# A change to a kernel

A Trainium2 kernel in raw Bass. Each change is traced through the code before it is run; then its result is given, and at the end why.

## The inputs

From the reference program:

~~~python
kernel_name = 'mk_gnn_preln_d4_gnn_r16_8eb32e'
~~~

The reference program's inputs, by name, type and shape:

~~~text
x: float32 [3125, 256]
src: int32 [103125]
dst: int32 [103125]
edge_type_64: int32 [103125]
edge_type_8: int32 [103125]
node_type_4: int32 [3125]
L0_gnn_k_linears: float32 [4, 256, 256]
L0_gnn_q_linears: float32 [4, 256, 256]
L0_gnn_v_linears: float32 [4, 256, 256]
L0_gnn_a_linears: float32 [4, 256, 256]
L0_gnn_relation_att: float32 [8, 4, 64, 64]
L0_gnn_relation_msg: float32 [8, 4, 64, 64]
L0_gnn_relation_pri: float32 [8, 4]
L0_gnn_skip: float32 [4]
L1_gnn_weight: float32 [256, 256]
L1_gnn_attn_l: float32 [4, 64]
L1_gnn_attn_r: float32 [4, 64]
L2_gnn_W_gc: float32 [256, 256]
L2_gnn_b_gc: float32 [256]
L2_gnn_W_res: float32 [256, 256]
L2_gnn_b_res: float32 [256]
L2_gnn_Wg: float32 [256, 64]
L2_gnn_bg: float32 [64]
L2_gnn_w1: float32 [64, 256, 512]
L2_gnn_b1: float32 [64, 512]
L2_gnn_w2: float32 [64, 512, 256]
L2_gnn_b2: float32 [64, 256]
L2_gnn_gamma: float32 [256]
L2_gnn_beta: float32 [256]
L3_gnn_query_emb: float32 [256]
L3_gnn_Wq: float32 [256, 256]
L3_gnn_bq: float32 [256]
L3_gnn_Wk: float32 [256, 256]
L3_gnn_bk: float32 [256]
L3_gnn_Wv: float32 [256, 256]
L3_gnn_bv: float32 [256]
L3_gnn_rel_w: float32 [64, 64]
L3_gnn_Wo: float32 [256, 256]
L3_gnn_bo: float32 [256]
L3_gnn_gamma: float32 [256]
L3_gnn_beta: float32 [256]
~~~

## The kernel

This version passes the check below. Parts that the changes do not touch are left out, as marked.

~~~python
import concourse.bass as bass
from concourse import mybir
from contextlib import ExitStack, contextmanager
F32, BF16, I32, U32 = mybir.dt.float32, mybir.dt.bfloat16, mybir.dt.int32, mybir.dt.uint32
ALU, ACT, AX = mybir.AluOpType, mybir.ActivationFunctionType, mybir.AxisListType
P = 128
N, E, D = 3125, 103125, 256
H, DK = 4, 64
NT, R8, R64 = 4, 8, 64
NB = -(-N // P)
NBP = NB + 1
NP = NBP * P
G = 4
# ... lines 14 to 17 left out
BI = 4
NBT = NI // BI
QS = 4
# ... lines 21 to 31 left out
class Stage:
    def __init__(self, nc, name):
        self.nc, self.name, self.ctx, self.sems = nc, name, ExitStack(), []
    def sb(self, name, shape, dt=F32):
        return self.ctx.enter_context(self.nc.sbuf_tensor(f"{self.name}_{name}", shape, dt))
    def ps(self, name, shape, dt=F32):
        return self.ctx.enter_context(self.nc.psum_tensor(f"{self.name}_{name}", shape, dt))
    def sem(self, name):
        s = self.nc.alloc_semaphore(f"{self.name}_{name}")
        self.sems.append(s)
        return s
    def sems_of(self, name, k):
        return [self.sem(f"{name}{i}") for i in range(k)]
# ... lines 45 to 55 left out
def rows(t, start, count=P):
    return t[bass.ds(start, count), :]
# ... lines 58 to 91 left out
def layer0_nodes(nc, A, T, K):
    with Stage(nc, "l0n") as S:
# ... lines 94 to 163 left out
        x_in, x_used = S.sems_of("x_in", 2), S.sems_of("x_used", 2)
        var_ready, root_ready = S.sems_of("var_ready", 2), S.sems_of("root_ready", 2)
        h_ready, t_ps, turned_in = S.sems_of("h_ready", 2), S.sems_of("t_ps", 2), S.sem("turned_in")
        typ_in = S.sem("typ_in")
        hT_ready, qkv_ps, kv_ready = (S.sem(k) for k in ("hT_ready", "qkv_ps", "kv_ready"))
        q_split, turn = S.sems_of("q_split", 2), S.sem("turn")
        big_ps, big_out, tab_ready, tab_out = S.sem("big_ps"), S.sem("big_out"), S.sems_of("tab_ready", 2), S.sems_of("tab_out", 2)
# ... lines 171 to 174 left out
        x0_in, rec_in, stored, itf_in, mask_built, sig_done = (S.sem(k) for k in ("x0_in", "rec_in", "stored", "itf_in", "mask_built", "sig_done"))
# ... lines 176 to 183 left out
        def _(sp):
            def load_types(i, count=2 * P):
                at_least(sp, hT_ready, i)
                r = snap(sp, i * (2 * P))
                sp.dma_start(typ[:, :, :].rearrange("p u n -> p (u n)")[:, 0:count],
                             A["node_type_4"].rearrange("(o n) -> o n", o=1)[:, bass.ds(r, count)].to_broadcast([P, count])).then_inc(typ_in, 16)
# ... lines 190 to 208 left out
            def step(i, more, last=False):
# ... lines 210 to 212 left out
                for u in range(2):
# ... lines 214 to 216 left out
                    sp.sem_inc(turn, 1)
# ... lines 218 to 241 left out
        def _(pool):
# ... lines 243 to 269 left out
            for i in range(NI):
                e0 = pool.value_load(K["items"][0:1, 0, i:i + 1], min_val=0, max_val=E)
                pool.dma_start(K["recs"][:, i, :, :].rearrange("p g c -> p (g c)"),
                               T["rec"][bass.ds(e0, EW), :].rearrange("(p g) c -> p (g c)", g=G)).then_inc(recs_in, 16)
            pool.wait_ge(recs_in, 16 * (NI + 1))
        @block.vector
        def _(dve):
# ... lines 277 to 307 left out
            def block_counts():
# ... lines 309 to 313 left out
                dve.sem_inc(cnt_built, 1)
# ... lines 315 to 355 left out
            def item_rows():
# ... lines 357 to 372 left out
                dve.tensor_scalar(K["items"][0:1, 3, :], K["items"][0:1, 2, :], QS - 1, None, ALU.bitwise_and)
# ... lines 374 to 384 left out
            def onehots(k):
                at_least(dve, oh_used, k)
                c0 = snap(dve, k * (HS * HG))
                for c in range(HS):
                    for out, w, v in ((ohl, P, lof), (ohh, NBP, hif)):
                        last = dve.tensor_tensor(out[c].rearrange("p (g k) -> p g k", g=HG), K["iota"][0:EC, 0:w].unsqueeze(1).to_broadcast([EC, HG, w]),
                                                 v[:, bass.ds(c0 + c * HG, HG)].unsqueeze(2).to_broadcast([EC, HG, w]), ALU.is_equal)
                last.then_inc(oh_built, 1)
            def normal(i):
                for u in range(2):
# ... lines 395 to 397 left out
                    dve.sem_inc(h_ready[u], 1)
                    dve.sem_inc(x_used[u], 1)
# ... lines 400 to 407 left out
            def split(i):
                for u in range(2):
                    at_least(dve, tab_out[u], snap(dve, i * 32))
                    dve.wait_ge(kv_ready, snap(dve, i + 1))
# ... lines 412 to 442 left out
        def _(pe):
# ... lines 444 to 457 left out
            def step(i, more):
# ... lines 459 to 473 left out
                pe.wait_ge(kv_ready, n)
# ... lines 475 to 482 left out
            def block_offsets():
                pe.wait_ge(cnt_built, 1)
                pe.matmul(pOff[:, 0:1], cnt[:, 0:NBP], ones[0:EC, :], start=True, stop=True)
                pe.matmul(pOff[:, 1:2], cnt[:, 1:NBP + 1], ones[0:EC, :], start=True, stop=True).then_inc(off_ps, 1)
            def item_starts():
                pe.wait_ge(nit_built, 1)
                pe.matmul(pOff[:, 2:3], lower[:, :], nit[:, :], start=True, stop=True).then_inc(ist_ps, 1)
            def item_sums():
                pe.wait_ge(val_built, 1)
                for j in range(2):
                    last = pe.matmul(pVal[j], ones[0:NBP, :], val[:, j, :], start=True, stop=True)
                last.then_inc(val_ps, 1)
            def degrees(k):
                pe.wait_ge(oh_built, snap(pe, k + 1))
                for c in range(HS):
                    for g in range(HG):
                        last = pe.matmul(pDeg, ohl[c][:, g * P:(g + 1) * P], ohh[c][:, g * NBP:(g + 1) * NBP], start=False, stop=False)
                last.then_inc(oh_used, 1)
            turn_rows(0)
            pe.wait_ge(types_real, 1)
            pe.transpose(pOff_t, ntr[:, :], K["ident"][0:NB, 0:NB]).then_inc(types_ps, 1)
            pe.wait_ge(w_in, 48)
            step(0, True)
            block_offsets()
            item_starts()
            step(1, True)
            item_sums()
            pe.wait_ge(rows_built, 1)
            pe.matmul(pDeg, zb[:, :], zb[:, 0:NBP], start=True, stop=False)
            with pe.Fori(FIRST, STEPS - 1) as i:
                step(snap(pe, i + 0), True)
                degrees(snap(pe, i - FIRST))
            step(STEPS - 1, False)
            degrees(HK // HS - 1)
            pe.matmul(pDeg, zb[:, :], zb[:, 0:NBP], start=False, stop=True).then_inc(deg_ps, 1)
        @block.scalar
        def _(act):
            def roots(i):
                for u in range(2):
                    root(nc, act, mv[:, u, :], K["eps"], var_ready[u], root_ready[u], snap(act, i + 1))
            def turned(i):
                at_least(act, hT_ready, i)
                for u in range(2):
                    act.wait_ge(t_ps[u], snap(act, i + 1))
                    act.activation(hR[:, :, u, :], pT[u][:, 0:2, :], ACT.Relu).then_inc(turned_in, 1)
            def step(i, more):
                n = snap(act, i + 1)
                if more:
                    roots(n)
                for u in range(2):
                    at_least(act, q_split[u], i)
                act.wait_ge(qkv_ps, n)
                act.activation(qs[:, :, :].rearrange("p u n -> p (u n)"), pQ[:, :], ACT.Copy)
                act.activation(kv[:, :, :, :], pKV[:, :, :, :], ACT.Copy).then_inc(kv_ready, 1)
                if more:
                    turned(n)
                for u in range(2):
                    at_least(act, tab_out[u], snap(act, i * 32))
                    for c in range(8):
                        k, hd = c // 4, c % 4
                        act.wait_ge(big_ps, snap(act, i * 16 + (u * 8 + c + 1)))
                        act.activation(tab[:, u, :, k, hd * DK:(hd + 1) * DK], pB[c % 2][:, :, :], ACT.Copy).then_inc(big_out, 1)
                    act.wait_ge(big_out, snap(act, i * 16 + (u * 8 + 8)))
                    act.sem_inc(tab_ready[u], 1)
            act.dma_start(skip[:, :], A["L0_gnn_skip"].rearrange("(o t) -> o t", o=1).to_broadcast([P, NT])).then_inc(skip_in, 16)
            act.wait_ge(blank, 1)
            act.dma_start(nty[0:NB - 1, :], A["node_type_4"][0:(NB - 1) * P].rearrange("(b p) -> b p", p=P)).then_inc(nodes_in, 16)
            act.dma_start(nty[NB - 1:NB, 0:N - (NB - 1) * P], A["node_type_4"][(NB - 1) * P:N].rearrange("(o p) -> o p", o=1)).then_inc(nodes_in, 16)
            for t, a in ((src, A["src"]), (dst, A["dst"]), (t8, A["edge_type_8"]), (t64, A["edge_type_64"])):
                act.dma_start(t[:, :], a.rearrange("(p t) -> p t", p=EC)).then_inc(edges_in, 16)
            act.wait_ge(skip_in, 16)
            act.activation(sig[:, :], skip[:, :], ACT.Sigmoid).then_inc(sig_done, 1)
            act.wait_ge(consts, 1)
            roots(0)
            turned(0)
            run_ahead(act, STEPS, step)
            act.wait_ge(deg_clip, 1)
            act.activation(dego[:, :], dego[:, :], ACT.Sqrt).then_inc(deg_root, 1)
def attention_items(nc, name, table, ridx, q, agg, T, K, rel=None):
    with Stage(nc, name) as S:
# ... lines 563 to 573 stand in the diff
        fl = S.sb("fl", [BI * G * H, P], BF16)
        flT = S.sb("flT", [P, BI * G, 2, H], BF16)
        crow = S.sb("crow", [1, BI * G, 2, H], BF16)
        oneb = S.sb("oneb", [1, P], BF16)
        cand = S.sb("cand", [P, BI, G, H])
        ch = S.sb("ch", [P, H, BI + 1])
        mxb = S.sb("mxb", [P, 2, H, BI + 1], BF16)
        df = S.sb("df", [P, 2, H, BI])
        fac = S.sb("fac", [P, 2, H, BI])
        z = S.sb("z", [P, BI * G * H])
        w = S.sb("w", [P, 2, BI, G, H])
        ohf = S.sb("ohf", [P, 2, G, P])
        vw = S.sb("vw", [P, VS, G, H, HV])
        part = S.sb("part", [P, H, HV])
        acc = S.sb("acc", [P, BI, H, HV])
        pQE = [S.ps(f"pQE{j}", [P, G, D]) for j in range(2)]
        pA = [S.ps(f"pA{j}", [P, 512]) for j in range(2)]
        pC = S.ps("pC", [P, 512])
        pD = S.ps("pD", [P, 512])
        pS = pC[0:BI * G * H, 0:P]
        pM = pC[:, 128:256].rearrange("p (i g k h) -> p i g k h", i=BI, g=G, k=2)
        pSh = pC[:, 256:320].rearrange("p (k h) -> p k h", k=BI * G)
# ... lines 596 to 602 stand in the diff
        sh_ps, z_ready, fac_ready, w_ready, ohf_ready = (S.sem(k) for k in ("sh_ps", "z_ready", "fac_ready", "w_ready", "ohf_ready"))
        vwa_ready, vwd_ready, a_ps, part_done, item_done = (S.sem(k) for k in ("vwa_ready", "vwd_ready", "a_ps", "part_done", "item_done"))
        key_done, ohrT_ready = S.sem("key_done"), S.sem("ohrT_ready")
        if first:
            dT = S.sb("dT", [P, 2, 8, P], BF16)
            dlf = K["dlf"][:, :, :]
            etb = S.sb("etb", [P, NI * G], BF16)
            pidi = S.sb("pidi", [P, 1], I32)
            pT = [pD[:, :].bitcast(BF16).rearrange("p (c k) -> p c k", c=8), pA[0][:, :].bitcast(BF16).rearrange("p (c k) -> p c k", c=8)]
            dlf_done, rows_bf, rows_ps, rows_T, rows_out, pen_in, pen_d, pen_set = (
                S.sem(k) for k in ("dlf_done", "rows_bf", "rows_ps", "rows_T", "rows_out", "pen_in", "pen_d", "pen_set"))
        else:
            relw = S.sb("relw", [R64, 3, DK], BF16)
            erow = S.sb("erow", [R64, BI * G * P], BF16)
            ohrT = S.sb("ohrT", [R64, 2, BI * G, P], BF16)
            erow_in = S.sem("erow_in")
        LAST = NI * G - 7 * P
        block = S.block()
        def live(m):
            return 0 <= m < NBT
        @block.sync
        def _(sp):
            if first:
                sp.wait_ge(rows_T, 1)
                sp.dma_start(T["drow"][0:7 * P, :].rearrange("(c k) p -> k c p", k=P), dT[:, 0, 0:7, :]).then_inc(rows_out, 16)
                sp.dma_start(T["drow"][7 * P:NI * G, :], dT[0:LAST, 0, 7, :]).then_inc(rows_out, 16)
                sp.wait_ge(rows_T, 2)
                sp.dma_start(T["erow"][0:7 * P, :].rearrange("(c k) p -> k c p", k=P), dT[:, 1, 0:7, :]).then_inc(rows_out, 16)
                sp.dma_start(T["erow"][7 * P:NI * G, :], dT[0:LAST, 1, 7, :]).then_inc(rows_out, 16)
                sp.wait_ge(rows_out, 64)
            else:
                sp.dma_start(relw[:, :, :].rearrange("p j d -> p (j d)"), rel[:, :]).then_inc(relw_in, 16)
            def load_rows(m):
                if m >= 2:
                    sp.wait_ge(ohT_ready, m - 1)
                sp.dma_start(drow[:, m % 2, :], T["drow"].rearrange("(o m k) p -> o m (k p)", o=1, m=NBT)[:, m, :].to_broadcast([P, BI * G * P])).then_inc(drow_in[m % 2], 16)
                if not first:
                    if m >= 1:
                        sp.wait_ge(ohrT_ready, m)
# ... lines 642 to 650 stand in the diff
                sp.wait_ge(item_done, n + 1)
                sp.dma_start(agg[bass.ds(b0, P), :], acc[:, n % BI, :, :].rearrange("p h c -> p (h c)"), cond=ends).then_inc(stored[n % BI], 16)
            load_rows(0)
            load_queries(0)
            if first:
                for h in range(H):
                    sp.dma_start(K["pen"][bass.ds(h, BI * G, H), :, 1:P + 1], T["drow"].rearrange("(m k) p -> k m p", k=BI * G)).then_inc(pen_in, 16)
            load_rows(1)
            for n in range(1, NI + 12):
                if n < NI:
                    if n % BI == 0 and n // BI + 1 < NBT:
                        load_rows(n // BI + 1)
                    load_queries(n)
                if n >= 12:
                    store(n - 12)
            for u in range(BI):
                sp.wait_ge(stored[u], 16 * (NI // BI))
        @block.gpsimd
        def _(pool):
            pool.memset(crow[:, :, 0, :], 0.0)
            pool.memset(crow[:, :, 1, :], BIG)
            pool.memset(oneb[:, :], 1.0)
            pool.memset(ch[:, :, 0:1], -BIG)
            pool.memset(acc[:, BI - 1, :, :], 0.0)
            if first:
                pool.memset(K["pen"][:, :, 0:1], -BIG)
                pool.memset(K["pn"][:, :, :, 0:1], -BIG)
                pool.iota(pidi[:, :], pattern=[[0, 1]], base=0, channel_multiplier=1)
            pool.drain().then_inc(consts, 1)
            for n in range(NI):
                if n >= SK:
                    pool.wait_ge(vwa_ready, n - SK + 1)
                    pool.wait_ge(vwd_ready, n - SK + 1)
                for g in range(G):
                    pool.indirect_dma_start(kv[:, n % SK, g, :], None, table[:, :],
                                            bass.IndirectOffsetOnAxis(ap=K["recs"][:, n, g, ridx:ridx + 1], axis=0)).then_inc(kv_ready[n % SK], 16)
        @block.vector
        def _(dve):
            dve.wait_ge(consts, 1)
            if first:
                recf = K["recs"][:, :, :, :].bitcast(F32)
                dve.tensor_tensor(dlf, recf[:, :, :, 2], K["itf"][:, :, 0:1].to_broadcast([P, NI, G]), ALU.subtract).then_inc(dlf_done, 1)
                dve.tensor_copy(etb[:, :], recf[:, :, :, 3].rearrange("p i g -> p (i g)"))
                dve.wait_ge(dlf_done, 1)
                dve.tensor_scalar(K["dlb"][:, :, :], dlf, -1.0, float(P), ALU.max, ALU.min).then_inc(rows_bf, 1)
                dve.tensor_copy(K["pidx"][:, :], pidi[:, :])
                itp = K["itf"][:, :, 2].rearrange("p (m j) -> p m j", j=BI)
                for h in range(H):
                    dve.tensor_copy(K["pn"][:, :, h, 1:BI + 1], itp)
                dve.drain().then_inc(prelude_done, 1)
                dve.wait_ge(prelude_done, 1)
            def onehots(m):
                if m >= 2:
                    dve.wait_ge(ohf_ready, BI * (m - 1))
                    dve.wait_ge(m_ps, m - 1)
                dve.tensor_tensor(oh[:, m % 2, :, :], K["iotab"][:, :].unsqueeze(1).to_broadcast([P, BI * G, P]),
                                  K["dlb"][:, BI * m:BI * m + BI, :].rearrange("p i g -> p (i g)").unsqueeze(2).to_broadcast([P, BI * G, P]),
                                  ALU.is_equal).then_inc(oh_ready, 1)
            def turned_onehots(m):
                dve.wait_ge(drow_in[m % 2], 16 * (m // 2 + 1))
                if m >= 2:
                    dve.wait_ge(qe_ps, BI * (m - 1))
                    dve.wait_ge(sh_ps, m - 1)
                dve.tensor_scalar(ohT[:, m % 2, :, :].rearrange("p k e -> p (k e)"), drow[:, m % 2, :], K["pidx"][:, 0:1], None, ALU.is_equal).then_inc(ohT_ready, 1)
                if not first:
                    dve.wait_ge(erow_in, 16 * (m + 1))
                    dve.tensor_scalar(ohrT[:, m % 2, :, :].rearrange("p k e -> p (k e)"), erow[:, :], K["pidx"][0:R64, 0:1], None, ALU.is_equal).then_inc(ohrT_ready, 1)
            def keys(n):
                dve.wait_ge(kv_ready[n % SK], 16 * G * (n // SK + 1))
                dve.wait_ge(qe_ps, n + 1)
                if not first:
                    key = kv[:, n % SK, :, 0:D].rearrange("p g (h d) -> p g h d", h=H)
                    dve.tensor_tensor(key, key, pR.unsqueeze(2).to_broadcast([P, G, H, DK]), ALU.add).then_inc(key_done, 1)
            def products(n):
                if not first:
                    dve.wait_ge(key_done, n + 1)
                dve.tensor_tensor(prod[:, n % 2, :, :], pQE[n % 2][:, :, :], kv[:, n % SK, :, 0:D], ALU.mult).then_inc(prod_done, 1)
            def scores(n):
                m, j = n // BI, n % BI
                dve.wait_ge(prod_done, n + 1)
                dve.tensor_reduce(sc[:, m % 2, G * H * j:G * H * (j + 1)], prod[:, n % 2, :, :].rearrange("p g (h d) -> p (g h) d", h=H), AX.X, ALU.add).then_inc(sc_ready, 1)
            def run_max(m):
                dve.wait_ge(s_ps, m + 1)
                if first and m == 0:
                    dve.wait_ge(pen_set, 1)
                dve.tensor_tensor_scan(run[:, :], K["pen"][:, m, 0:P], pS, 0.0, ALU.add, ALU.max).then_inc(run_done, 1)
            def run_ends(m):
                dve.wait_ge(run_done, m + 1)
                if m >= 1:
                    dve.wait_ge(fl_ps, m)
                dve.scalar_tensor_tensor(out=fl[:, :], in0=K["pen"][:, m, 1:P + 1], scalar=0.0, in1=run[:, :], op0=ALU.is_lt, op1=ALU.mult).then_inc(fl_ready, 1)
            def candidates(m):
                dve.wait_ge(m_ps, m + 1)
                dve.tensor_copy(cand[:, :, :, :], pM[:, :, :, 1, :])
                dve.drain()
                dve.tensor_tensor(cand[:, :, :, :], pM[:, :, :, 0, :], cand[:, :, :, :], ALU.subtract).then_inc(cand_done, 1)
                if m >= 1:
                    dve.tensor_copy(ch[:, :, 0], mxb[:, (m - 1) % 2, :, BI])
            def block_max(m):
                dve.wait_ge(cand_done, m + 1)
                dve.tensor_reduce(ch[:, :, 1:BI + 1].rearrange("p h i -> p i h"), cand[:, :, :, :].rearrange("p i g h -> p i h g"), AX.X, ALU.max).then_inc(ch_done, 1)
            def node_max(m):
                dve.wait_ge(ch_done, m + 1)
                dve.tensor_tensor_scan(mxb[:, m % 2, :, :].rearrange("p h i -> p (h i)"), K["pn"][:, m, :, :].rearrange("p h i -> p (h i)"),
                                       ch[:, :, :].rearrange("p h i -> p (h i)"), 0.0, ALU.add, ALU.max).then_inc(mx_ready, 1)
            def drop(m):
                dve.wait_ge(mx_ready, m + 1)
                dve.tensor_tensor(df[:, m % 2, :, :], mxb[:, m % 2, :, 0:BI], mxb[:, m % 2, :, 1:BI + 1], ALU.subtract).then_inc(d1_done, 1)
            def drop_new(m):
                dve.wait_ge(d1_done, m + 1)
                dve.scalar_tensor_tensor(out=df[:, m % 2, :, :], in0=K["pn"][:, m, :, 1:BI + 1], scalar=2.0, in1=df[:, m % 2, :, :], op0=ALU.mult, op1=ALU.add).then_inc(df_ready, 1)
            def shifted(m):
                dve.wait_ge(sh_ps, m + 1)
                if m >= 1:
                    dve.wait_ge(w_ready, m)
                dve.tensor_tensor(z[:, :], sc[:, m % 2, :], pSh.rearrange("p k h -> p (k h)"), ALU.subtract).then_inc(z_ready, 1)
            def weigh(n):
                m, j, v = n // BI, n % BI, n % VS
                dve.wait_ge(w_ready, m + 1)
                if n >= VS:
                    dve.wait_ge(a_ps, n - VS + 1)
                dve.tensor_copy(vw[:, v, :, :, DK], w[:, m % 2, j, :, :])
                dve.tensor_tensor(vw[:, v, AW:G, :, 0:DK], kv[:, n % SK, AW:G, D:2 * D].rearrange("p g (h d) -> p g h d", h=H),
                                  w[:, m % 2, j, AW:G, :].unsqueeze(3).to_broadcast([P, G - AW, H, DK]), ALU.mult).then_inc(vwd_ready, 1)
            def rescale(n):
                m, j = n // BI, n % BI
                dve.wait_ge(fac_ready, m + 1)
                if n:
                    dve.wait_ge(item_done, n)
                dve.tensor_tensor(part[:, :, :], acc[:, (n - 1) % BI, :, :], fac[:, m % 2, :, j].unsqueeze(2).to_broadcast([P, H, HV]), ALU.mult).then_inc(part_done, 1)
            def merge(n):
                dve.wait_ge(part_done, n + 1)
                dve.wait_ge(a_ps, n + 1)
                if n >= BI:
                    dve.wait_ge(stored[n % BI], 16 * (n // BI))
                dve.tensor_tensor(acc[:, n % BI, :, :], part[:, :, :], pA[n % 2][:, 0:H * HV].rearrange("p (h c) -> p h c", h=H), ALU.add).then_inc(item_done, 1)
            turned_onehots(0)
            for t in range(-BI, NI + BI):
                m, j = divmod(t, BI)
                n, r, x = t + BI, t - 3, t - 1
                if first and t == -2:
                    dve.wait_ge(pen_in, 16 * H)
                    dve.tensor_tensor(K["pen"][:, :, 1:P], K["pen"][:, :, 1:P], K["pen"][:, :, 2:P + 1], ALU.subtract).then_inc(pen_d, 1)
                    dve.wait_ge(pen_d, 1)
                    dve.tensor_scalar(K["pen"][:, :, 1:P], K["pen"][:, :, 1:P], 0.0, -BIG, ALU.is_lt, ALU.mult)
                    dve.memset(K["pen"][:, :, P:P + 1], -BIG)
                    dve.drain().then_inc(pen_set, 1)
                if live(m) and j == 1:
                    candidates(m)
                    block_max(m)
                if 0 <= r < NI:
                    rescale(r)
                if live(m) and j == 1:
                    node_max(m)
                if n < NI:
                    keys(n)
                    products(n)
                if live(m) and j == 0:
                    run_max(m)
                if live(m) and j == 1:
                    drop(m)
                if 0 <= r < NI:
                    merge(r)
                if live(m) and j == 0:
                    run_ends(m)
                if live(m) and j == 1:
                    shifted(m)
                    drop_new(m)
                if n < NI:
                    scores(n)
                if j == 2 and m + 2 < NBT:
                    turned_onehots(m + 2)
                if j == 3 and m + 1 < NBT:
                    onehots(m + 1)
                if 0 <= x < NI:
                    weigh(x)
        @block.tensor
        def _(pe):
            pe.wait_ge(consts, 1)
            if first:
                pe.wait_ge(rows_bf, 1)
                for c in range(8):
                    k = P if c < 7 else LAST
                    last = pe.transpose(pT[0][0:k, c, :], K["dlb"][:, :, :].rearrange("p i g -> p (i g)")[:, c * P:c * P + k], K["identb"][:, :])
                last.then_inc(rows_ps, 1)
                for c in range(8):
                    k = P if c < 7 else LAST
                    last = pe.transpose(pT[1][0:k, c, :], etb[:, c * P:c * P + k], K["identb"][:, :])
                last.then_inc(rows_ps, 1)
                pe.wait_ge(rows_T, 2)
            else:
                pe.wait_ge(relw_in, 16)
# ... lines 843 to 854 stand in the diff
                        pe.wait_ge(key_done, n)
                    for g in range(G):
                        for i in range(3):
                            last = pe.matmul(pR[:, g, :], ohrT[:, m % 2, G * j + g, :], relw[:, i, :], start=(i == 0), stop=(i == 2))
                last.then_inc(qe_ps, 1)
            def turn_scores(m):
                pe.wait_ge(sc_ready, BI * (m + 1))
                if m >= 1:
                    pe.wait_ge(run_done, m)
                pe.transpose(pS, sc[:, m % 2, :], K["ident"][:, :]).then_inc(s_ps, 1)
            def turn_ends(m):
                pe.wait_ge(fl_ready, m + 1)
                if m >= 1:
                    pe.wait_ge(flT_ready, m)
                pe.transpose(pFL[:, 0, :, :].rearrange("p c h -> p (c h)"), fl[:, :], K["identb"][0:BI * G * H, 0:BI * G * H])
                pe.transpose(pFL[:, 1, :, :].rearrange("p c h -> p (c h)"), K["pen"][:, m, 1:P + 1], K["identb"][0:BI * G * H, 0:BI * G * H]).then_inc(fl_ps, 1)
            def spread(m):
                pe.wait_ge(oh_ready, m + 1)
                if m >= 1:
                    pe.wait_ge(cand_done, m)
                pe.wait_ge(flT_ready, m + 1)
                pe.matmul(pM.rearrange("p i g k h -> p (i g k h)"), oneb[:, :], crow[:, :, :, :].rearrange("p c k h -> p (c k h)"), start=True, stop=False)
                for c in range(BI * G):
                    last = pe.matmul(pM[:, c // G, c % G, :, :].rearrange("p k h -> p (k h)"), oh[:, m % 2, c, :], flT[:, c, :, :].rearrange("p k h -> p (k h)"), start=False, stop=(c == BI * G - 1))
                last.then_inc(m_ps, 1)
            def shift(m):
                pe.wait_ge(mx_ready, m + 1)
                if m >= 1:
                    pe.wait_ge(z_ready, m)
                for c in range(BI * G):
                    last = pe.matmul(pSh[:, c, :], ohT[:, m % 2, c, :], mxb[:, m % 2, :, 1 + c // G], start=True, stop=True)
                last.then_inc(sh_ps, 1)
            def sums(n):
                v = n % VS
                pe.wait_ge(vwa_ready, n + 1)
                pe.wait_ge(vwd_ready, n + 1)
                if n >= 2:
                    pe.wait_ge(item_done, n - 1)
                for g in range(G):
                    last = pe.matmul(pA[n % 2][:, 0:H * HV], ohf[:, n % 2, g, :], vw[:, v, g, :, :].rearrange("p h c -> p (h c)"), start=(g == 0), stop=(g == G - 1))
                last.then_inc(a_ps, 1)
            queries(0)
            for t in range(-BI, NI + BI):
                m, j = divmod(t, BI)
                n = t + BI
                if live(m) and j == 0:
                    turn_scores(m)
                if live(m) and j == 1:
                    shift(m)
                if n + 1 < NI:
                    queries(n + 1)
                if live(m) and j == 0:
                    turn_ends(m)
                    spread(m)
                if 0 <= t - 2 < NI:
                    sums(t - 2)
        @block.scalar
        def _(act):
            if first:
                act.wait_ge(rows_ps, 1)
                act.activation(dT[:, 0, 0:7, :], pT[0][:, 0:7, :], ACT.Copy)
                act.activation(dT[0:LAST, 0, 7, :], pT[0][0:LAST, 7, :], ACT.Copy).then_inc(rows_T, 1)
                act.wait_ge(rows_ps, 2)
                act.activation(dT[:, 1, 0:7, :], pT[1][:, 0:7, :], ACT.Copy)
                act.activation(dT[0:LAST, 1, 7, :], pT[1][0:LAST, 7, :], ACT.Copy).then_inc(rows_T, 1)
            def widen(n):
                m, j = n // BI, n % BI
                act.wait_ge(oh_ready, m + 1)
                if n >= 2:
                    act.wait_ge(a_ps, n - 1)
                act.activation(ohf[:, n % 2, :, :], oh[:, m % 2, G * j:G * j + G, :], ACT.Copy).then_inc(ohf_ready, 1)
            def weigh(n, g0, g1):
                m, j, v = n // BI, n % BI, n % VS
                act.wait_ge(w_ready, m + 1)
                if n >= VS:
                    act.wait_ge(a_ps, n - VS + 1)
                for g in range(g0, g1):
                    for h in range(H):
                        last = act.activation(vw[:, v, g, h, 0:DK], kv[:, n % SK, g, D + h * DK:D + (h + 1) * DK], ACT.Copy, scale=w[:, m % 2, j, g, h:h + 1])
                if g1 == AW:
# ... lines 935 to 961 left out
def layer12_nodes(nc, A, T, K, M):
    WX = D + 2 * H
    with Stage(nc, "l12n") as S:
# ... lines 965 to 999 left out
        x_in, ag_in, g_in = S.sems_of("x_in", NA), S.sems_of("ag_in", NA), S.sems_of("g_in", NG)
        t_ps, aT_ready, o_ps, x1_ready, var_ready, root_ready, h_ready, h_ps, hT_ready, x_ps, tb_ready = (
            S.sem(k) for k in ("t_ps", "aT_ready", "o_ps", "x1_ready", "var_ready", "root_ready", "h_ready", "h_ps", "hT_ready", "x_ps", "tb_ready"))
        tb_out = S.sems_of("tb_out", TB)
        z_ready, e_ready, var2_ready, root2_ready, x2_ready, n_ready, hs_ready, stored = (
            S.sem(k) for k in ("z_ready", "e_ready", "var2_ready", "root2_ready", "x2_ready", "n_ready", "hs_ready", "stored"))
        hs_out = S.sems_of("hs_out", 2)
# ... lines 1007 to 1010 left out
        def _(sp):
# ... lines 1012 to 1021 left out
            for j, (a, b) in enumerate(zip(GT, GT[1:])):
                sp.wait_ge(x2_ready, j + 1)
                sp.dma_start(chunk("x2", a, b), x[:, a:b, :]).then_inc(stored, 16)
                sp.wait_ge(hs_ready, j + 1)
                sp.dma_start(chunk("table2", a, b), hs[:, j % 2, 0:b - a, :]).then_inc(hs_out[j % 2], 16)
            sp.wait_ge(stored, 16 * NG)
# ... lines 1028 to 1030 left out
        def _(pool):
# ... lines 1032 to 1034 left out
            for t in range(NBP):
                j = t // GW
                pool.indirect_dma_start(gd[:, t, :], None, T["table1"][:, :], bass.IndirectOffsetOnAxis(ap=di[:, t:t + 1], axis=0)).then_inc(g_in[j], 16)
                pool.indirect_dma_start(gs[:, t, :], None, T["tablel"][:, :], bass.IndirectOffsetOnAxis(ap=si[:, t:t + 1], axis=0)).then_inc(g_in[j], 16)
# ... lines 1039 to 1182 left out
        def _(act):
# ... lines 1184 to 1186 left out
            with nc.allow_non_contiguous_dma(reason="the ends of the first 3328 edges, once"):
# ... lines 1188 to 1235 left out
def sum_items(nc, name, table, A, T, K, M):
    with Stage(nc, name) as S:
# ... lines 1238 to 1246 left out
        many = lambda k: S.sems_of(k, SL)
# ... lines 1248 to 1253 left out
        def _(pool):
# ... lines 1255 to 1259 left out
            for i in range(NI):
# ... lines 1261 to 1263 left out
                for g in range(G):
                    pool.indirect_dma_start(row[:, s, g, 0:D], None, table[:, :],
                                            bass.IndirectOffsetOnAxis(ap=idx[:, i, g:g + 1], axis=0)).then_inc(row_ready[s], 16)
# ... lines 1267 to 1308 left out
        def _(act):
            for i in range(NI):
# ... lines 1311 to 1315 left out
                last = act.activation(all_agg[:, bass.ds(b, 1), :].rearrange("p b c -> p (b c)"), acc[:, s, :], ACT.Copy)
# ... lines 1317 to 1329 left out
def route(nc, A, T, K, M):
    with Stage(nc, "gate") as S:
# ... lines 1332 to 1348 left out
        before = S.sb("before", [P, P], BF16)
# ... lines 1350 to 1359 left out
        to = S.sb("to", [P, NBP, 2], I32)
# ... lines 1361 to 1384 left out
        def _(pool):
# ... lines 1386 to 1395 left out
            for t in range(NBP):
                for k in range(2):
                    pool.indirect_dma_start(T["xslot"][:, :], bass.IndirectOffsetOnAxis(ap=to[:, t, k:k + 1], axis=0), xx[:, t, :], None).then_inc(sent, 16)
# ... lines 1399 to 1592 left out
def experts(nc, A, T, K):
    with Stage(nc, "exp") as S:
        HC = HID // P
        U = 8
# ... lines 1597 to 1609 left out
        w_in, stored = S.sems_of("w_in", U), S.sems_of("stored", U)
# ... lines 1611 to 1616 left out
        def _(sp):
            sp.wait_ge(zeroed, 1)
            sp.dma_start(T["yslot"][SLOTS:SLOTS + P, :], zero[:, :]).then_inc(dump, 16)
            def load(i, u):
                e = sp.value_load(K["tiles"][0:1, 0, bass.ds(i * U + u, 1)], min_val=0, max_val=EX - 1)
                live = sp.value_load(K["tiles"][0:1, 1, bass.ds(i * U + u, 1)], min_val=0, max_val=1)
                need(sp, y_ready, i - 1, u)
                sp.sem_inc(turn, 1)
                sp.dma_start(w1[:, u, :, :], A["L2_gnn_w1"][bass.ds(e, 1), :, :].rearrange("e (p c) n -> p (e c) n", c=2), cond=live).then_inc(w_in[u], 16)
                sp.dma_start(w2[:, u, :, :], A["L2_gnn_w2"][bass.ds(e, 1), :, :].rearrange("e (c p) n -> p (e c) n", p=P), cond=live).then_inc(w_in[u], 16)
                sp.dma_start(x[:, u, :], rows(T["xslot"], snap(sp, (i * U + u) * P)), cond=live).then_inc(w_in[u], 16)
                sp.dma_start(b1[:, u, :], A["L2_gnn_b1"][bass.ds(e, 1), :].rearrange("e (m p) -> (e m) p", p=P)).then_inc(w_in[u], 16)
                sp.dma_start(b2[:, u, :], A["L2_gnn_b2"][bass.ds(e, 1), :].to_broadcast([P, D]), cond=live).then_inc(w_in[u], 16)
            for u in range(U):
                load(0, u)
            def step(i):
                for u in range(U):
                    r = snap(sp, (i * U + u) * P)
                    need(sp, y_ready, i, u)
                    sp.sem_inc(turn, 1)
                    sp.dma_start(rows(T["yslot"], r), y[:, u, :]).then_inc(stored[u], 16)
# ... lines 1638 to 1644 left out
            for u in range(U):
                sp.wait_ge(stored[u], 16 * (NTILE // U))
# ... lines 1647 to 1650 left out
        def _(pe):
            def turn_rows(i, u):
                pe.wait_ge(w_in[u], snap(pe, (i + 1) * 80))
                need(pe, xT_ready, *((i, u - 2) if u >= 2 else (i - 1, u + U - 2)))
                for c in range(2):
                    pe.transpose(pX[u % 2][:, c, :], x[:, u, bass.ds(c, P, 2)], K["ident"][:, :])
# ... lines 1657 to 1692 left out
        def _(dve):
# ... lines 1694 to 1698 left out
            def result(i, u):
                at_least(dve, stored[u], snap(dve, i * 16))
# ... lines 1701 to 1711 left out
def combine(nc, A, T, K, M):
    with Stage(nc, "comb") as S:
        U = 4
# ... lines 1715 to 1728 left out
        y_in = S.sems_of("y_in", U)
# ... lines 1730 to 1749 left out
        def _(pool):
            for t in range(NBP):
                if t >= U:
                    pool.wait_ge(y_done, t - U + 1)
                for k in range(2):
                    pool.indirect_dma_start(ya[:, t % U, k, :], None, T["yslot"][:, :], bass.IndirectOffsetOnAxis(ap=K["slot"][:, t, k:k + 1], axis=0)).then_inc(y_in[t % U], 16)
        @block.vector
        def _(dve):
            dve.wait_ge(c_in, 32)
            dve.tensor_reduce(va[:, :], K["mask"][:, :, 0, :], AX.X, ALU.add).then_inc(va_ready, 1)
            def first(t):
# ... lines 1761 to 1770 left out
            for t in range(NBP):
                first(t)
# ... lines 1773 to 1823 left out
def layer3_nodes(nc, A, T, K, M):
    with Stage(nc, "l3n") as S:
# ... lines 1826 to 1848 left out
        var_ready, root_ready, hp_ready, h_ready, en_ready, e_ps, eT_ready, q_ps, kv_ready, first_ready, q_split = (
            S.sem(k) for k in ("var_ready", "root_ready", "hp_ready", "h_ready", "en_ready", "e_ps", "eT_ready", "q_ps", "kv_ready", "first_ready", "q_split"))
        q_out, kv_out = S.sems_of("q_out", R), S.sems_of("kv_out", R)
# ... lines 1852 to 1857 left out
        def _(sp):
# ... lines 1859 to 1861 left out
            for t in range(NBP):
                sp.wait_ge(kv_ready, t + 1)
# ... lines 1864 to 1942 left out
        def _(pe):
# ... lines 1944 to 1950 left out
            def projected(t):
                pe.wait_ge(eT_ready, t + 1)
                if t >= 2:
                    pe.wait_ge(kv_ready, t - 1)
# ... lines 1955 to 1969 left out
        def _(act):
# ... lines 1971 to 1982 left out
            def stored(t):
# ... lines 1984 to 1988 left out
                act.activation(kv[:, t % R, :, :].rearrange("p k n -> p (k n)"), pK[t % 2][:, :], ACT.Copy).then_inc(kv_ready, 1)
            rooted(0)
            rooted(1)
            for t in range(NBP + 1):
# ... lines 1993 to 1998 left out
                if t:
                    stored(t - 1)
def output(nc, A, T, K, out):
    with Stage(nc, "fin") as S:
# ... lines 2003 to 2021 left out
        ag_in, v_in, h_in, x_in = (S.sems_of(k, NC) for k in ("ag_in", "v_in", "h_in", "x_in"))
        none_ready, v_masked, x_shifted, a_ready, a_ps, aT_ready, o_ps, o_used, var_ready, root_ready, y_ready, stored = (
            S.sem(k) for k in ("none_ready", "v_masked", "x_shifted", "a_ready", "a_ps", "aT_ready", "o_ps", "o_used", "var_ready", "root_ready", "y_ready", "stored"))
# ... lines 2025 to 2030 left out
        def _(sp):
# ... lines 2032 to 2036 left out
            for j, (c0, c1) in enumerate(zip(CT, CT[1:])):
                sp.wait_ge(y_ready, j + 1)
                full = min(c1, LAST)
                sp.dma_start(out[c0 * P:full * P, :].rearrange("(b p) c -> p b c", p=P), h[:, c0:full, :]).then_inc(stored, 16)
            sp.dma_start(out[LAST * P:N, :], h[0:N - LAST * P, LAST, :]).then_inc(stored, 16)
            sp.wait_ge(stored, 16 * (NC + 1))
# ... lines 2043 to 2159 left out
        sb = lambda name, shape, dt=F32: ctx.enter_context(nc.sbuf_tensor(f"k_{name}", shape, dt))
# ... lines 2161 to 2203 left out
~~~

## The check

Each version is built for the chip and then run in the instruction-level simulator with its race detector on. The run must end, and the outputs must be finite and agree with the reference within bounds. A version can fail by a data race, a semaphore race, a deadlock, NaN or inf, wrong values, a read of memory that it has not written, or a refusal by the build. The simulator fills memory that was never written with NaN and refuses most reads of bytes that still belong to an earlier tile.

## Change 1, to the kernel above

~~~diff
--- before.py
+++ after.py
@@ -563,11 +563,14 @@
         SK = 10
         VS = 3
         first = rel is None
+        QL = 2 * QS if first else QS
+        LEAD = 3
+        QPARTS = 3 if first else 1
         kv = S.sb("kv", [P, SK, G, 2 * D])
         oh = S.sb("oh", [P, 2, BI * G, P], BF16)
         ohT = S.sb("ohT", [P, 2, BI * G, P], BF16)
         drow = S.sb("drow", [P, 2, BI * G * P], BF16)
-        qb = S.sb("qb", [P, QS, 3, D], BF16)
+        qb = S.sb("qb", [P, QL, 3, D], BF16)
         prod = S.sb("prod", [P, 2, G, D])
         sc = S.sb("sc", [P, 2, BI * G * H])
         run = S.sb("run", [BI * G * H, P])
@@ -596,7 +599,7 @@
         pFL = pC[:, 320:384].bitcast(BF16).rearrange("p (k c h) -> p k c h", k=2, c=BI * G)
         pR = pD[:, 0:G * DK].rearrange("p (g d) -> p g d", g=G)
         consts, prelude_done, relw_in = S.sem("consts"), S.sem("prelude_done"), S.sem("relw_in")
-        kv_ready, q_in, drow_in, stored = S.sems_of("kv_ready", SK), S.sems_of("q_in", QS), S.sems_of("drow_in", 2), S.sems_of("stored", BI)
+        kv_ready, q_in, drow_in, stored = S.sems_of("kv_ready", SK), S.sems_of("q_in", QL), S.sems_of("drow_in", 2), S.sems_of("stored", BI)
         oh_ready, ohT_ready, qe_ps, prod_done, sc_ready = (S.sem(k) for k in ("oh_ready", "ohT_ready", "qe_ps", "prod_done", "sc_ready"))
         s_ps, run_done, fl_ready, fl_ps, flT_ready, m_ps = (S.sem(k) for k in ("s_ps", "run_done", "fl_ready", "fl_ps", "flT_ready", "m_ps"))
         cand_done, ch_done, mx_ready, d1_done, df_ready = (S.sem(k) for k in ("cand_done", "ch_done", "mx_ready", "d1_done", "df_ready"))
@@ -642,9 +645,15 @@
                     sp.dma_start(erow[:, :], T["erow"].rearrange("(o m k) p -> o m (k p)", o=1, m=NBT)[:, m, :].to_broadcast([R64, BI * G * P])).then_inc(erow_in, 16)
             def load_queries(n):
                 b0 = sp.value_load(K["items"][0:1, 1, n:n + 1], min_val=0, max_val=NB * P)
-                if n >= QS:
-                    sp.wait_ge(qe_ps, n - QS + 1)
-                sp.dma_start(qb[:, n % QS, :, :].rearrange("p j n -> p (j n)"), q[bass.ds(b0, P), :]).then_inc(q_in[n % QS], 16)
+                if n >= QL:
+                    sp.wait_ge(qe_ps, n - QL + 1)
+                if not first:
+                    sp.dma_start(qb[:, n % QL, :, :].rearrange("p j n -> p (j n)"), q[bass.ds(b0, P), :]).then_inc(q_in[n % QL], 16)
+                    return
+                for i in range(QPARTS):
+                    if n >= QL:
+                        sp.wait_ge(kv_ready[(n - LEAD) % SK], 16 * (G * ((n - LEAD) // SK) + i + 1))
+                    sp.dma_start(qb[:, n % QL, i, :], q[bass.ds(b0, P), i * D:(i + 1) * D]).then_inc(q_in[n % QL], 16)
             def store(n):
                 b0 = sp.value_load(K["items"][0:1, 1, n:n + 1], min_val=0, max_val=NB * P)
                 ends = sp.value_load(K["items"][0:1, 5, n:n + 1], min_val=0, max_val=1)
@@ -843,12 +852,12 @@
             def queries(n):
                 m, j = n // BI, n % BI
                 pe.wait_ge(ohT_ready, m + 1)
-                pe.wait_ge(q_in[n % QS], 16 * (n // QS + 1))
+                pe.wait_ge(q_in[n % QL], 16 * QPARTS * (n // QL + 1))
                 if n >= 2:
                     pe.wait_ge(prod_done, n - 1)
                 for g in range(G):
                     for i in range(3):
-                        last = pe.matmul(pQE[n % 2][:, g, :], ohT[:, m % 2, G * j + g, :], qb[:, n % QS, i, :], start=(i == 0), stop=(i == 2))
+                        last = pe.matmul(pQE[n % 2][:, g, :], ohT[:, m % 2, G * j + g, :], qb[:, n % QL, i, :], start=(i == 0), stop=(i == 2))
                 if not first:
                     pe.wait_ge(ohrT_ready, m + 1)
                     if n >= 1:
~~~

### Trace

1. The hunks in order.
 - Hunk 1 adds `QL` (8 when `first`, otherwise 4), `LEAD = 3` and `QPARTS` (3 or 1), and gives `qb` QL slots.
 - Hunk 2 sizes the semaphore list `q_in` by QL.
 - Hunk 3 rewrites `load_queries`. When `first`, it issues three DMAs of D columns each, every one behind a wait on `kv_ready` for n >= 8. Otherwise it issues the old single DMA.
 - Hunk 4 changes the `queries` wait on `q_in` and its slot index of `qb`.

2. Space for `qb`. It grows in the first stage from 4*3*256*2 = 6144 to 12288 bytes per partition. The stage's buffers are all printed, with HV = 65 read from `vw[..., DK]` and the 0:DK slices, and `kv` at four bytes by the default of `sb`.
 - kv 81920, oh, ohT and drow 24576, qb 12288, prod 8192, sc and run 1024: 128000.
 - fl, flT, crow and oneb 1024, cand 256, ch and mxb 160, df and fac 256, z 256, w 512: 130464.
 - ohf 4096, vw 12480, part 1040, acc 4160: 152240.
 - dT 4096, etb at most 2048 (LAST <= 128 gives NI <= 256), pidi 4: 158388.
 
 The `rel` stage replaces the last three and half of qb by relw 384, erow 4096 and ohrT 8192, which is 158772 bytes. That stage is unchanged and already fits, so the first stage's new total stays below one that is built, if the resident K buffers are the same in both. No fault appears here.

3. The `rel` path. QL = 4 and QPARTS = 1. `load_queries` waits `qe_ps` >= n - 3, issues one DMA and returns. `queries` waits 16 * (n // 4 + 1). Each line reduces to its old form, so the stage with `rel` is untouched.

4. Completion of the new query parts in the first stage. For n = 0 the three DMAs write `qb[:, 0, 0, :]`, `[:, 0, 1, :]` and `[:, 0, 2, :]`, each from `q[bass.ds(b0, P), i * D:(i + 1) * D]`, and raise `q_in[0]` by 48. PE waits 16*3*(0+1) = 48, the full sum. For n = 8 the slot is again 0 and the wait is 96. The DMAs of n = 8 come after `qe_ps` >= 1, which PE raises after its own wait for 48, so no increment of the second round can help fill the first. For n = 9 the slot is 1 and `qe_ps` >= 2. The three DMAs sharing one semaphore are therefore harmless on this side: only the total is waited for. The matmuls read the same [P, 256] slices as before, all three written.

5. Reuse of a `qb` slot. The DMA of n = 8 overwrites slot 0 after `qe_ps` >= 1, which the last matmul of query 0 raises. The Trainium skill's TensorE page has matmuls complete in program order, so every read of slot 0 has ended. In a middle trip, n = 20 takes slot 4 and waits `qe_ps` >= 13, which is query 12, the slot's previous user. That memory order holds.

6. Could the added wait deadlock? For n = 8, SP waits on `kv_ready[5]`. Pool gathers item 5 with no wait, as 5 < SK. For n = 20, SP waits on `kv_ready[7]`, second round, for item 17. Pool issues item 17 after `vwa_ready` and `vwd_ready` >= 8, which is item 7. DVE weighs item 7 at t = 8, after `keys(12)`, and that needs no query past query 12. Queries through 19 were loaded earlier by SP. Stores that SP makes first, such as `store(7)` in trip 19, need `item_done` 8: `merge(7)` runs at t = 10, after keys(14) in the same trip. All of these lie behind query 20, so no cycle closes. In the last trip n = NI - 1 waits on item NI - 4, which is gathered. The counts asked for never exceed 16*G*(round + 1).

7. What does each added wait count? The line is `sp.wait_ge(kv_ready[(n - LEAD) % SK], 16 * (G * ((n - LEAD) // SK) + i + 1))`. For n = 8: slot 5, round 0, thresholds 16, 32 and 48 for i = 0, 1, 2. The producer is
 `for g in range(G): pool.indirect_dma_start(kv[:, n % SK, g, :], ...).then_inc(kv_ready[n % SK], 16)`,
 four gathers issued one after another with no wait between them, all raising `kv_ready[5]`, from 0 to 64. The thresholds 16, 32 and 48 are thus intermediate values while four DMAs are in flight on the same semaphore.

8. Can different increments meet the threshold 16? The Trainium skill's DMA page says that a DMA runs on up to 16 engines that finish independently, each posting +1, and that with two DMAs in flight on one semaphore a wait for the first one's 16 can be met by early completions of the second; it asks for one semaphore per in-flight slot. So 16 may be reached by gather g = 0, or by parts of g = 0 to 3. Pool issue order does not settle it, since the page says DMAs through one engine or queue are not ordered in completion. Is there any wait between the gathers? Between g and g + 1 the Pool loop has none. The wait is ambiguous.

9. Does the ambiguity matter for data? SP reads no `kv` bytes; it only paces the query parts. `keys(n)` on DVE still waits the full 16 * G * (n // SK + 1). So no wrong data follows, only a wait whose satisfying increments are undetermined, which is what a semaphore race check looks for. For n = 13 the slot is 0, round 1, thresholds 80, 96 and 112 out of 128: the same pattern, on every n >= 8.

10. Does the printed code contain such a partial wait elsewhere that would show it is accepted? `kv_ready` is read by DVE at 64 per round, `rows_out` at 64, `pen_in` at 16 * H, `recs_in` at 16 * (NI + 1), `w_in` in `experts` at 80 per round. `erow_in` is waited at 16 * (m + 1), but SP waits `ohrT_ready` >= m before issuing the next, so only one is in flight. `drow_in` and `stored` are split per slot. All the printed waits are for complete groups, so none shows a partial wait accepted.

11. Weighing. Memory, space, counts of `q_in` and progress close. The one standing fault is the partial wait on `kv_ready`, first met at n = 8 in the first attention stage, present whatever the schedule because the four gathers are unordered. The forecast is a semaphore race. The remaining doubt is whether the detector treats Pool's gathers as completing in order.

Verdict before the run: it fails with a semaphore race (chance of passing: 12 in 100).

### Result

The version failed with a semaphore race.

~~~text
SemaphoreRace: SP (I-92371) waits for semaphore $108 l0e_kv_ready5 >= 16, which can be met by Pool (I-18094) (incremented it to 16) and also by Pool (I-18103) (incremented it to 64): on hardware the wait may pass after either.
~~~

## Trying a fix

Steps 7 and 8 found this fault: SP's threshold 16 on `l0e_kv_ready5` is n = 8, i = 0, and Pool's 16 and 64 are unordered gathers of item 5. A repair needs complete counts; pacing each part by a different whole item keeps the three parts staggered.

~~~diff
--- before.py
+++ after.py
@@ -653,5 +653,6 @@
                 for i in range(QPARTS):
                     if n >= QL:
-                        sp.wait_ge(kv_ready[(n - LEAD) % SK], 16 * (G * ((n - LEAD) // SK) + i + 1))
+                        k = n - LEAD - QPARTS + 1 + i
+                        sp.wait_ge(kv_ready[k % SK], 16 * G * (k // SK + 1))
                     sp.dma_start(qb[:, n % QL, i, :], q[bass.ds(b0, P), i * D:(i + 1) * D]).then_inc(q_in[n % QL], 16)
             def store(n):
~~~

For n = 8 the parts wait for 64 on slots 3, 4 and 5, each needing all four gathers. Item 15 raises slot 5 only after `vwd_ready` >= 6, and DVE reaches that after its own wait for 64, so those increments follow the counted ones. The new risk is progress: item n - 3 needs item n - 13 weighed, which needs query n - 8, already loaded. Space and `q_in` counts stay. Chance of passing: 92 in 100.

The patched version passed the check.

The run confirms that the patch cures the fault: the waits ask for complete counts, and the run ends with outputs within bounds, though not on a chip. Part 0 now follows all of item n - 5, so pacing by single gathers is given up. "A repair needs complete counts" is too strong: with a wait on Pool after each gather, the later increments would follow the counted ones, and the partial counts could stay. The progress forecast rests on `vwa_ready`, whose increment is left out.

## Why change 1 failed

The deciding rule is that, on a semaphore that several DMAs raise together, an increment which a wait does not count must be ordered after that wait or after the increments that it counts. At threshold 16 the check's message names two gathers of item 5, and the later one is ordered after neither the wait nor the first gather's increment. The Trainium skill's DMA page supports it: transfers in flight on one semaphore fill each other's counts. Before the change the four gathers stood as they do now, but the printed wait on them, in `keys`, asked for the full sum of a round, and `load_queries` waited on `qe_ps` alone.

SP reads no `kv` bytes, so the early pass would upset pacing and no data. No chip run is shown.

The trace in hindsight. The forecast was right. Steps 7 and 8 decided it, and step 9 correctly found that only pacing is at stake.

Step 2 has one false number, "158772 bytes": 158388 - 6148 - 6144 + 12672 gives 158768, which changes nothing. That step also infers HV and relies on K buffers whose lines are left out.

Step 10 claims too much in "All the printed waits are for complete groups": the increments behind `pe.wait_ge(w_in, 48)` and `dve.wait_ge(c_in, 32)` stand in lines left out.

The progress argument of step 6 leans on ScalarE lines partly left out; the patched version, which waits for the whole of item n - 3, ran to its end.

The result settles step 11's doubt: the detector does not take Pool's gathers as completing in order.

To carry over. When a change adds a wait on a semaphore that several DMAs raise together, check that every increment which the threshold leaves out is ordered after the wait or after the counted ones. Where nothing orders the members in flight, the threshold has to be their full sum. To pace several steps, each can wait for a different whole group, or each member can have its own semaphore.
